# A change to a kernel

A Trainium2 kernel in Tile for eight cores. Each change is traced through the code before it is run; then its result is given, and at the end why.

## The inputs

From the reference program:

~~~python
kernel_name = 'mk_flamingo_gated_d1_seqx_r4_421739'
~~~

The reference program's inputs, by name, type and shape, before any split over the cores:

~~~text
x: bfloat16 [2, 1024, 256]
ctx_1024: bfloat16 [2, 77, 256]
fside_BxS2_0: bfloat16 [2, 77]
g_xattn: bfloat16 [1]
g_ffn: bfloat16 [1]
L0_xattn_Wq: bfloat16 [256, 1024]
L0_xattn_Wk: bfloat16 [256, 1024]
L0_xattn_Wv: bfloat16 [256, 1024]
L0_xattn_Wo: bfloat16 [1024, 256]
L0_ffn_wr: bfloat16 [256, 8]
L0_ffn_br: bfloat16 [8]
L0_ffn_w1: bfloat16 [8, 256, 1024]
L0_ffn_b1: bfloat16 [8, 1024]
L0_ffn_w2: bfloat16 [8, 1024, 256]
L0_ffn_b2: bfloat16 [8, 256]
~~~

## The kernel

This version passes the check below.

~~~python
import concourse.bass as bass
from concourse import mybir
from concourse.libnrt import CoreAddress, get_dma_mask_from_physical
from concourse.masks import make_identity
from concourse.replica_groups import logical_to_physical_core_id
F32 = mybir.dt.float32
BF = mybir.dt.bfloat16
I32 = mybir.dt.int32
F16 = mybir.dt.float16
U32 = mybir.dt.uint32
ALU = mybir.AluOpType
ACT = mybir.ActivationFunctionType
AX = mybir.AxisListType
EPS = 1e-5
def input_shard_spec():
    return {
        "x": ("core_a", ("core_b", "hbm"), None),
        "ctx_1024": ("core_a", None, None),
        "fside_BxS2_0": ("core_a", None),
    }
def kernel(tc, ins, outs):
    nc = tc.nc
    x = ins["x"][0]
    ctx = ins["ctx_1024"][0]
    S = 77
    with tc.sbuf_pool(name="sb", bufs=1) as sb, tc.psum_pool(name="ps", bufs=8) as ps, tc.manual_schedule():
        uid = [0]
        def T(shape, dt, name):
            return sb.tile(shape, dt, name=name)
        zz = T([128, 256], BF, "zz")
        def PB(dt=F32, warm=0):
            uid[0] += 1
            p = ps.tile([128, 512 if dt == F32 else 1024], dt, name=f"ps{uid[0]}", tag="ps")
            o = p[:].bitcast(F32) if dt == BF else p[:]
            for _ in range(warm):
                nc.tensor.matmul(o[:, 0:256], lhsT=zz[:, 0:128], rhs=zz[:], start=True, stop=True)
            return p
        xb = T([128, 2, 256], BF, "xb")
        cb = T([S, 256], BF, "cb")
        Wq = T([128, 2, 1024], BF, "Wq")
        Wk = T([128, 2, 1024], BF, "Wk")
        Wv = T([128, 2, 1024], BF, "Wv")
        Wo = T([128, 8, 256], BF, "Wo")
        W1 = T([128, 8, 2, 1024], BF, "W1")
        W2 = T([128, 8, 8, 256], BF, "W2")
        ind = T([S, 1], BF, "ind")
        wr = T([128, 2, 8], BF, "wr")
        br = T([128, 8], BF, "br")
        b1 = T([8, 1024], BF, "b1")
        b2 = T([8, 256], BF, "b2")
        gx = T([128, 2], BF, "gx")
        nc.sync.dma_start(out=xb[:], in_=x.rearrange("(t p) f -> p t f", p=128))
        nc.scalar.dma_start(out=cb[:], in_=ctx)
        nc.sync.dma_start(out=Wk[:], in_=ins["L0_xattn_Wk"].rearrange("(k p) f -> p k f", p=128))
        wqv = ins["L0_xattn_Wq"].rearrange("(k p) f -> p k f", p=128)
        nc.scalar.dma_start(out=Wq[:, :, 0:512], in_=wqv[:, :, 0:512])
        nc.sync.dma_start(out=Wq[:, :, 512:1024], in_=wqv[:, :, 512:1024])
        nc.sync.dma_start(out=Wv[:], in_=ins["L0_xattn_Wv"].rearrange("(k p) f -> p k f", p=128))
        nc.scalar.preload_act_table(ACT.Exp)
        nc.sync.dma_start(out=ind[:], in_=ins["fside_BxS2_0"][0].rearrange("(p o) -> p o", o=1))
        nc.sync.dma_start(out=wr[:], in_=ins["L0_ffn_wr"].rearrange("(k p) e -> p k e", p=128))
        nc.sync.dma_start(out=br[:], in_=ins["L0_ffn_br"][None, :].to_broadcast([128, 8]))
        nc.sync.dma_start(out=gx[:, 0:1], in_=ins["g_xattn"][None, :].to_broadcast([128, 1]))
        nc.sync.dma_start(out=gx[:, 1:2], in_=ins["g_ffn"][None, :].to_broadcast([128, 1]))
        nc.sync.dma_start(out=Wo[:], in_=ins["L0_xattn_Wo"].rearrange("(j p) f -> p j f", p=128))
        nc.sync.dma_start(out=b1[:], in_=ins["L0_ffn_b1"][:, :])
        nc.sync.dma_start(out=b2[:], in_=ins["L0_ffn_b2"][:, :])
        for e in range(8):
            nc.sync.dma_start(out=W1[:, e], in_=ins["L0_ffn_w1"][e].rearrange("(k p) f -> p k f", p=128))
        for k in range(8):
            for e0, e1 in (((0, 8),) if k < 7 else ((0, 4), (4, 8))):
                nc.sync.dma_start(out=W2[:, e0:e1, k, :], in_=ins["L0_ffn_w2"][e0:e1, k * 128:(k + 1) * 128, :].rearrange("e p h -> p e h"))
        nc.vector.memset(zz[:], 0.0)
        ident = T([128, 128], BF, "ident")
        make_identity(nc, ident[:])
        epsm = T([128, 2], F32, "epsm")
        nc.vector.memset(epsm[:], -0.5)
        nmx = [T([128, 128], BF, f"nmx{i}") for i in range(2)]
        for t in nmx:
            nc.vector.memset(t[:], 0.0)
        vb = [T([S, 8, 65], BF, f"vb{n}") for n in range(2)]
        for t in vb:
            nc.vector.memset(t[:, :, 64:65], 1.0)
        ones = T([128, 128], BF, "ones")
        nc.vector.memset(ones[:], 1.0)
        sel = T([128, 8, S], BF, "sel")
        nc.vector.memset(sel[:], 0.0)
        E8 = T([8, 512], BF, "E8")
        nc.vector.memset(E8[:], 0.0)
        mv1 = T([128, 2, 2], F32, "mv1")
        st1 = T([128, 2, 6], F32, "st1")
        rs1 = T([128, 2], F32, "rs1")
        ve1 = T([128, 2], F32, "ve1")
        for i in range(2):
            nc.vector.bn_stats(out=st1[:, i], in_=xb[:, i])
            nc.vector.bn_aggr(out=mv1[:, i], in_=st1[:, i])
        nc.vector.tensor_scalar(out=ve1[:], in0=mv1[:, :, 1], scalar1=EPS, scalar2=None, op0=ALU.add)
        nc.gpsimd.tensor_tensor(out=rs1[:], in0=ve1[:], in1=epsm[:], op=ALU.pow)
        for s in range(2):
            v = sel[64 * s:64 * s + 64]
            nc.gpsimd.affine_select(out=v, in_=v, pattern=[[-1, 8], [0, S]], compare_op=ALU.not_equal, fill=1.0, base=0, channel_multiplier=1)
        triU = T([128, 128], BF, "triU")
        nc.gpsimd.memset(triU[:], 1.0)
        nc.gpsimd.affine_select(out=triU[:], in_=triU[:], pattern=[[1, 128]], compare_op=ALU.is_gt, fill=0.0, base=0, channel_multiplier=-1)
        iota = T([128, 8, 64], F16, "iota")
        nc.gpsimd.iota(iota[:], [[256, 8], [1, 64]], base=0, channel_multiplier=0, allow_small_or_imprecise_dtypes=True)
        iota8 = T([128, 8], F32, "iota8")
        nc.gpsimd.iota(iota8[:], [[1, 8]], base=0, channel_multiplier=0, allow_small_or_imprecise_dtypes=True)
        base = T([128, 2, 8], BF, "base")
        nc.gpsimd.iota(base[:], [[0, 2], [2, 8]], base=0, channel_multiplier=0, allow_small_or_imprecise_dtypes=True)
        e8v = E8[:].rearrange("p (e c) -> p e c", e=8)
        nc.gpsimd.affine_select(out=e8v, in_=e8v, pattern=[[-1, 8], [0, 64]], compare_op=ALU.not_equal, fill=1.0, base=0, channel_multiplier=1)
        xn = [T([128, 256], BF, f"xn{i}") for i in range(2)]
        xnT = T([128, 2, 256], BF, "xnT")
        cT = T([128, 2, S], BF, "cT")
        pc = PB(BF, 14)
        for k in range(2):
            nc.tensor.transpose(pc[:, k * 80:k * 80 + S], cb[:, k * 128:(k + 1) * 128], ident[0:S, 0:S])
        nc.scalar.copy(out=cT[:], in_=pc[:, 0:160].rearrange("p (k s) -> p k s", k=2)[:, :, 0:S])
        for i in range(2):
            nc.vector.tensor_scalar(out=xn[i][:], in0=xb[:, i], scalar1=mv1[:, i, 0:1], scalar2=rs1[:, i:i + 1], op0=ALU.subtract, op1=ALU.mult)
        qT = [T([128, 2, 256], BF, f"qT{b}") for b in range(4)]
        kT = [T([128, 4, S], BF, f"kT{b}") for b in range(2)]
        for b in range(2):
            p = PB()
            for j in range(4):
                for k in range(2):
                    nc.tensor.matmul(p[:, j * S:j * S + S], lhsT=Wk[:, k, (4 * b + j) * 128:(4 * b + j + 1) * 128], rhs=cT[:, k, :], start=(k == 0), stop=(k == 1))
            nc.scalar.copy(out=kT[b][:].rearrange("p j s -> p (j s)"), in_=p[:, 0:4 * S])
        px = PB(BF)
        for i in range(2):
            for k in range(2):
                nc.tensor.transpose(px[:, k * 256 + i * 128:k * 256 + i * 128 + 128], xn[i][:, k * 128:(k + 1) * 128], ident[:])
        nc.vector.tensor_copy(out=xnT[:], in_=px[:, 0:512].rearrange("p (k t) -> p k t", k=2))
        for b in range(4):
            p = PB()
            for j in range(2):
                for k in range(2):
                    nc.tensor.matmul(p[:, j * 256:j * 256 + 256], lhsT=Wq[:, k, (2 * b + j) * 128:(2 * b + j + 1) * 128], rhs=xnT[:, k, :], start=(k == 0), stop=(k == 1))
            nc.scalar.copy(out=qT[b][:], in_=p[:].rearrange("p (j t) -> p j t", t=256))
        indf = T([S, 1], F32, "indf")
        def vproj(n):
            p = PB()
            for k in range(2):
                nc.tensor.matmul(p[0:S], lhsT=cT[:, k, :], rhs=Wv[:, k, n * 512:(n + 1) * 512], start=(k == 0), stop=(k == 1))
            nc.scalar.activation(vb[n][:, :, 0:64], p[0:S].rearrange("p (h d) -> p h d", d=64), ACT.Copy, scale=indf[:])
        def q_of(i, a, jj, s):
            return qT[2 * a + jj // 2][64 * s:64 * s + 64, jj % 2, i * 128:(i + 1) * 128]
        def k_of(a, jj, s):
            return kT[a][64 * s:64 * s + 64, jj, :]
        nmT = [T([128, 128], BF, f"nmT{i}") for i in range(2)]
        def rowmax(i, a, w=0):
            p = [PB(), PB(F32, w)]
            for jj in range(4):
                for s in range(2):
                    nc.tensor.matmul(p[s][:, jj * S:jj * S + S], lhsT=q_of(i, a, jj, s), rhs=k_of(a, jj, s), start=True, stop=True)
            for s in range(2):
                nc.vector.tensor_reduce(out=nmx[i][:, 64 * s + 4 * a:64 * s + 4 * a + 4], in_=p[s][:, 0:4 * S].rearrange("p (j s) -> p j s", s=S), axis=AX.X, op=ALU.max, negate=True)
        def nmt(i, w=0):
            pt = PB(BF, w)
            nc.tensor.transpose(pt[:, 0:128], nmx[i][:], ident[:])
            nc.scalar.copy(out=nmT[i][:], in_=pt[:, 0:128])
        pT = {(i, a, s): T([S, 4, 128], BF, f"pT{i}{a}{s}") for i in range(2) for a in range(2) for s in range(2)}
        psc = {}
        def score(i, a, w=0):
            psc[i, a] = p = [PB(), PB(F32, w)]
            for jj in range(4):
                for s in range(2):
                    nc.tensor.matmul(p[s][0:S, jj * 128:jj * 128 + 128], lhsT=k_of(a, jj, s), rhs=q_of(i, a, jj, s), start=(jj == 0), stop=False)
        def expo(i, a):
            p = psc[i, a]
            for jj in range(4):
                for s in range(2):
                    r = slice(64 * s, 64 * s + 64)
                    nc.tensor.matmul(p[s][0:S, jj * 128:jj * 128 + 128], lhsT=sel[r, 4 * a + jj, :], rhs=nmT[i][r, :], start=False, stop=(jj == 3))
            for s in range(2):
                nc.scalar.activation(pT[i, a, s][:].rearrange("p j t -> p (j t)"), p[s][0:S], ACT.Exp, scale=0.125)
        cx = {(i, a): T([128, 4, 2, 64], BF, f"cx{i}{a}") for i in range(2) for a in range(2)}
        rc = {(i, a, s): T([128, 4], F32, f"rc{i}{a}{s}") for i in range(2) for a in range(2) for s in range(2)}
        cxT = {(i, a): T([128, 4, 128], BF, f"cxT{i}{a}") for i in range(2) for a in range(2)}
        x2 = [T([128, 256], F32, f"x2{i}") for i in range(2)]
        def pv(i, a, w=0):
            p = [PB(), PB(F32, w)]
            for s in range(2):
                for jj in range(4):
                    nc.tensor.matmul(p[s][:, jj * 65:jj * 65 + 65], lhsT=pT[i, a, s][:, jj, :], rhs=vb[a][:, 2 * jj + s, :], start=True, stop=True)
            v = [p[s][:, 0:260].rearrange("p (h d) -> p h d", d=65) for s in range(2)]
            for s in range(2):
                nc.vector.reciprocal(out=rc[i, a, s][:], in_=v[s][:, :, 64])
            for s in range(2):
                nc.vector.tensor_tensor(out=cx[i, a][:, :, s, :], in0=v[s][:, :, 0:64], in1=rc[i, a, s][:, :, None].to_broadcast([128, 4, 64]), op=ALU.mult)
        def cxt(i, a, copy, w=0):
            pt = PB(BF, w)
            for j in range(4):
                nc.tensor.transpose(pt[:, j * 128:(j + 1) * 128], cx[i, a][:, j].rearrange("p s d -> p (s d)"), ident[:])
            copy(out=cxT[i, a][:].rearrange("p j t -> p (j t)"), in_=pt[:, 0:512])
        def pair(shape, dt, name):
            return [T(shape, dt, f"{name}{i}") for i in range(2)]
        mv, st, rs, ve = pair([128, 2], F32, "mv"), pair([128, 6], F32, "st"), pair([128, 1], F32, "rs"), pair([128, 1], F32, "ve")
        nmr, tsc, sc, m8 = pair([128, 1], F32, "nmr"), pair([128, 8], F32, "tsc"), pair([128, 8], F32, "sc"), pair([128, 8], F32, "m8")
        i8, oh, jk, code = pair([128, 8], U32, "i8"), pair([128, 8], BF, "oh"), pair([128, 8], F32, "jk"), pair([128, 1], F32, "code")
        xh, xl, xn2, P = pair([128, 256], BF, "xh"), pair([128, 256], BF, "xl"), pair([128, 256], BF, "xn2_"), pair([128, 512], BF, "P")
        x2T = pair([128, 2, 128], F32, "x2T")
        cs = T([128, 8], F32, "cs")
        wrf = T([128, 2, 8], F32, "wrf")
        identf = T([128, 128], F32, "identf")
        pw, pu = {}, {}
        def wo(i, a, w=0):
            if a == 0:
                pw[i] = PB(F32, w)
            for j in range(4):
                nc.tensor.matmul(pw[i][:, 0:256], lhsT=cxT[i, a][:, j], rhs=Wo[:, 4 * a + j, :], start=(a == 0 and j == 0), stop=(a == 1 and j == 3))
            if a == 0:
                return
            nc.vector.scalar_tensor_tensor(out=x2[i][:], in0=pw[i][:, 0:256], scalar=tg[:, 0:1], in1=xb[:, i], op0=ALU.mult, op1=ALU.add)
            nc.vector.bn_stats(out=st[i][:], in_=x2[i][:])
            nc.vector.bn_aggr(out=mv[i][:], in_=st[i][:])
            nc.vector.tensor_scalar(out=ve[i][:], in0=mv[i][:, 1:2], scalar1=EPS, scalar2=None, op0=ALU.add)
            nc.gpsimd.tensor_tensor(out=rs[i][:], in0=ve[i][:], in1=epsm[:, 0:1], op=ALU.pow)
        def route_t(i, w=0):
            pt = PB(F32, w)
            for k in range(2):
                nc.tensor.transpose(pt[:, k * 128:(k + 1) * 128], x2[i][:, k * 128:(k + 1) * 128], identf[:])
            nc.scalar.copy(out=x2T[i][:].rearrange("p k t -> p (k t)"), in_=pt[:, 0:256])
        def route_u(i, w=0):
            u = PB(F32, w)
            for k in range(2):
                nc.tensor.matmul(u[:, 0:8], lhsT=x2T[i][:, k], rhs=wrf[:, k, :], start=(k == 0), stop=(k == 1))
            nc.vector.tensor_scalar(out=nmr[i][:], in0=mv[i][:, 0:1], scalar1=rs[i][:], scalar2=-1.0, op0=ALU.mult, op1=ALU.mult)
            nc.vector.scalar_tensor_tensor(out=tsc[i][:], in0=cs[:], scalar=nmr[i][:], in1=br[:], op0=ALU.mult, op1=ALU.add)
            nc.vector.scalar_tensor_tensor(out=sc[i][:], in0=u[:, 0:8], scalar=rs[i][:], in1=tsc[i][:], op0=ALU.mult, op1=ALU.add)
            nc.vector.max_with_indices(m8[i][:], i8[i][:], sc[i][:])
            nc.vector.tensor_scalar(out=oh[i][:], in0=iota8[:], scalar1=i8[i][:, 0:1], scalar2=None, op0=ALU.is_equal)
            nc.scalar.activation(xn2[i][:], x2[i][:], ACT.Identity, bias=nmr[i][:], scale=rs[i][:])
        def route_c(i):
            pu[i] = c = PB()
            nc.tensor.matmul(c[:, 0:8], lhsT=ones[:], rhs=base[:, 0], start=True, stop=False)
            if i:
                nc.tensor.matmul(c[:, 0:8], lhsT=ones[:], rhs=oh[0][:], start=False, stop=False)
            nc.tensor.matmul(c[:, 0:8], lhsT=triU[:], rhs=oh[i][:], start=False, stop=True)
            nc.vector.scalar_tensor_tensor(out=jk[i][:], in0=c[:, 0:8], scalar=1.0, in1=oh[i][:], op0=ALU.mult, op1=ALU.mult, accum_out=code[i][:])
            nc.vector.tensor_scalar(out=P[i][:], in0=iota[:].rearrange("p e c -> p (e c)"), scalar1=code[i][:], scalar2=None, op0=ALU.is_equal)
        rowmax(0, 0, 2)
        score(0, 0)
        rowmax(0, 1)
        score(0, 1)
        nc.scalar.copy(out=indf[:], in_=ind[:])
        nmt(0, 1)
        expo(0, 0)
        rowmax(1, 0)
        expo(0, 1)
        vproj(0)
        rowmax(1, 1)
        vproj(1)
        score(1, 0)
        pv(0, 0)
        score(1, 1)
        nmt(1)
        expo(1, 0)
        pv(0, 1)
        expo(1, 1)
        nc.scalar.preload_act_table(ACT.Gelu)
        tg = T([128, 2], F32, "tg")
        nc.scalar.activation(tg[:], gx[:], ACT.Tanh)
        cxt(0, 0, nc.vector.tensor_copy)
        b1T = T([128, 8, 8], F32, "b1T")
        pb = PB(BF)
        for f in range(8):
            nc.tensor.transpose(pb[:, 8 * f:8 * f + 8], b1[:, f * 128:(f + 1) * 128], ident[0:8, 0:8])
        nc.scalar.copy(out=b1T[:].rearrange("p f e -> p (f e)"), in_=pb[:, 0:64])
        pcs = PB()
        for k in range(2):
            nc.tensor.matmul(pcs[:, 0:8], lhsT=ones[:], rhs=wr[:, k, :], start=(k == 0), stop=(k == 1))
        cxt(0, 1, nc.vector.tensor_copy)
        nc.vector.tensor_copy(out=cs[:], in_=pcs[:, 0:8])
        nc.vector.tensor_copy(out=wrf[:], in_=wr[:])
        nc.vector.tensor_copy(out=identf[:], in_=ident[:])
        wo(0, 0)
        pv(1, 0)
        wo(0, 1)
        cxt(1, 0, nc.scalar.copy)
        pv(1, 1)
        route_t(0)
        wo(1, 0)
        cxt(1, 1, nc.scalar.copy)
        route_u(0)
        wo(1, 1)
        route_c(0)
        route_t(1)
        pg = [PB(), PB()]
        for k in range(2):
            nc.tensor.matmul(pg[k][:], lhsT=xn2[0][:, k * 128:(k + 1) * 128], rhs=P[0][:], start=True, stop=False)
        route_u(1)
        route_c(1)
        for i in range(2):
            nc.scalar.copy(out=xh[i][:], in_=x2[i][:])
        xsT = [[T([128, 256], BF, f"xsT{k}{c}") for c in range(2)] for k in range(2)]
        for k in range(2):
            nc.tensor.matmul(pg[k][:], lhsT=xn2[1][:, k * 128:(k + 1) * 128], rhs=P[1][:], start=False, stop=True)
        for k in range(2):
            nc.scalar.copy(out=xsT[k][0][:], in_=pg[k][:, 0:256])
            nc.vector.tensor_copy(out=xsT[k][1][:], in_=pg[k][:, 256:512])
        PT = T([128, 4, 2, 128], BF, "PT")
        pt = PB(BF)
        for g in range(4):
            for i in range(2):
                nc.tensor.transpose(pt[:, g * 256 + i * 128:g * 256 + i * 128 + 128], P[i][:, g * 128:(g + 1) * 128], ident[:])
        nc.vector.tensor_copy(out=PT[:], in_=pt[:].rearrange("p (g i t) -> p g i t", g=4, i=2))
        hT = [T([128, 512], BF, f"hT{f}") for f in range(8)]
        hp = [T([128, 512], F32, f"hp{f}") for f in range(8)]
        for f in range(8):
            p = PB()
            for e in range(8):
                for k in range(2):
                    nc.tensor.matmul(p[:, 64 * e:64 * e + 64], lhsT=W1[:, e, k, f * 128:(f + 1) * 128], rhs=xsT[k][e // 4][:, 64 * (e % 4):64 * (e % 4) + 64], start=(e == 0 and k == 0), stop=(e == 7 and k == 1))
            nc.vector.tensor_tensor(out=hp[f][:].rearrange("p (e c) -> p e c", e=8), in0=p[:].rearrange("p (e c) -> p e c", e=8), in1=b1T[:, f, :, None].to_broadcast([128, 8, 64]), op=ALU.add)
            nc.scalar.activation(hT[f][:], hp[f][:], ACT.Gelu)
        for i in range(2):
            nc.vector.tensor_tensor(out=xl[i][:], in0=x2[i][:], in1=xh[i][:], op=ALU.subtract)
        yb = [T([128, 256], BF, f"yb{g}") for g in range(4)]
        py = [PB() for g in range(4)]
        for g in range(4):
            nc.tensor.matmul(py[g][:, 0:256], lhsT=E8[:, g * 128:(g + 1) * 128], rhs=b2[:], start=True, stop=False)
        po = [PB(), PB()]
        for k in range(8):
            if k == 6:
                for i in range(2):
                    nc.tensor.matmul(po[i][:, 0:256], lhsT=ident[:], rhs=xh[i][:], start=True, stop=False)
                    nc.tensor.matmul(po[i][:, 0:256], lhsT=ident[:], rhs=xl[i][:], start=False, stop=False)
            for g in range(4):
                for s in range(2):
                    nc.tensor.matmul(py[g][64 * s:64 * s + 64, 0:256], lhsT=hT[k][:, g * 128 + 64 * s:g * 128 + 64 * s + 64], rhs=W2[:, 2 * g + s, k, :], start=False, stop=(k == 7))
        for g in range(4):
            if g % 2:
                nc.vector.tensor_scalar(out=yb[g][:], in0=py[g][:, 0:256], scalar1=tg[:, 1:2], scalar2=None, op0=ALU.mult)
            else:
                nc.scalar.activation(yb[g][:], py[g][:, 0:256], ACT.Copy, scale=tg[:, 1:2])
        fo = [T([128, 256], BF, f"fo{i}") for i in range(2)]
        for g in range(4):
            for i in range(2):
                nc.tensor.matmul(po[i][:, 0:256], lhsT=PT[:, g, i], rhs=yb[g][:], start=False, stop=(g == 3))
        nc.vector.tensor_copy(out=fo[0][:], in_=po[0][:, 0:256])
        nc.scalar.copy(out=fo[1][:], in_=po[1][:, 0:256])
        pieces = [(i, h) for i in range(2) for h in range(2)]
        every = [T([64, 7, 256], BF, f"every{i}{h}") for i, h in pieces]
        for t in every:
            nc.gpsimd.memset(t[:], 0.0)
        ov = outs[0][:, :, :].flatten_outer_dims().rearrange("(r t h p) f -> h p r t f", p=64, t=2, h=2)
        with tc.collective(replica_groups=[list(range(8))], shared_outs=[t[:] for t in every], sems=4) as cc:
            for arm in tc.SwitchCoreId([mybir.EngineType.Pool], n=128):
                rank = arm.logical % 8
                first = logical_to_physical_core_id(arm.logical - rank)
                if rank:
                    to = CoreAddress.from_physical(first)
                    mask = get_dma_mask_from_physical(arm.pa.phys, first)
                    for n, (i, h) in enumerate(pieces):
                        cc.remote_dma(every[n][:, rank - 1], fo[i][64 * h:64 * h + 64, :], remote_sem=cc.sems[n], pid=to.pnc, routing_id=to.rid, dma_engine_mask=mask)
                else:
                    total = sum(bin(get_dma_mask_from_physical(logical_to_physical_core_id(arm.logical + r), arm.pa.phys)).count("1") for r in range(1, 8))
                    cc.wait_entry_barrier(synchronizes=[t[:] for t in every])
                    for n in range(4):
                        cc.wait_inc(cc.sems[n], total, acquire=[every[n][:]])
        for i, h in pieces:
            nc.scalar.dma_start(out=ov[h, :, 0, i], in_=fo[i][64 * h:64 * h + 64, :])
        for n, (i, h) in enumerate(pieces):
            nc.sync.dma_start(out=ov[h, :, 1:8, i], in_=every[n][:])
~~~

## The check

Each version is built for the chip and then run in the instruction-level simulator with its race detector on. The run must end, and the outputs must be finite and agree with the reference within bounds. A version can fail by a data race, a semaphore race, a deadlock, NaN or inf, wrong values, a read of memory that it has not written, or a refusal by the build. The simulator fills memory that was never written with NaN and refuses most reads of bytes that still belong to an earlier tile. Tile gives a tile its slot at its first write; tiles of one tag take their slots in the order in which the code first writes them, while other ready work may be reordered; a deadlock over slots is found when the kernel is built.

## Change 1, to the kernel above

~~~diff
--- before.py
+++ after.py
@@ -35,6 +35,8 @@
             for _ in range(warm):
                 nc.tensor.matmul(o[:, 0:256], lhsT=zz[:, 0:128], rhs=zz[:], start=True, stop=True)
             return p
+        def fill(n):
+            PB(F32, n)
         xb = T([128, 2, 256], BF, "xb")
         cb = T([S, 256], BF, "cb")
         Wq = T([128, 2, 1024], BF, "Wq")
@@ -73,8 +75,6 @@
         nc.vector.memset(zz[:], 0.0)
         ident = T([128, 128], BF, "ident")
         make_identity(nc, ident[:])
-        epsm = T([128, 2], F32, "epsm")
-        nc.vector.memset(epsm[:], -0.5)
         nmx = [T([128, 128], BF, f"nmx{i}") for i in range(2)]
         for t in nmx:
             nc.vector.memset(t[:], 0.0)
@@ -90,12 +90,11 @@
         mv1 = T([128, 2, 2], F32, "mv1")
         st1 = T([128, 2, 6], F32, "st1")
         rs1 = T([128, 2], F32, "rs1")
-        ve1 = T([128, 2], F32, "ve1")
         for i in range(2):
             nc.vector.bn_stats(out=st1[:, i], in_=xb[:, i])
+        for i in range(2):
             nc.vector.bn_aggr(out=mv1[:, i], in_=st1[:, i])
-        nc.vector.tensor_scalar(out=ve1[:], in0=mv1[:, :, 1], scalar1=EPS, scalar2=None, op0=ALU.add)
-        nc.gpsimd.tensor_tensor(out=rs1[:], in0=ve1[:], in1=epsm[:], op=ALU.pow)
+        nc.gpsimd.tensor_scalar(out=rs1[:], in0=mv1[:, :, 1], scalar1=EPS, scalar2=-0.5, op0=ALU.add, op1=ALU.pow)
         for s in range(2):
             v = sel[64 * s:64 * s + 64]
             nc.gpsimd.affine_select(out=v, in_=v, pattern=[[-1, 8], [0, S]], compare_op=ALU.not_equal, fill=1.0, base=0, channel_multiplier=1)
@@ -143,7 +142,11 @@
             p = PB()
             for k in range(2):
                 nc.tensor.matmul(p[0:S], lhsT=cT[:, k, :], rhs=Wv[:, k, n * 512:(n + 1) * 512], start=(k == 0), stop=(k == 1))
-            nc.scalar.activation(vb[n][:, :, 0:64], p[0:S].rearrange("p (h d) -> p h d", d=64), ACT.Copy, scale=indf[:])
+            v = p[0:S].rearrange("p (h d) -> p h d", d=64)
+            if n:
+                nc.vector.tensor_scalar(out=vb[n][:, :, 0:64], in0=v, scalar1=indf[:], scalar2=None, op0=ALU.mult)
+            else:
+                nc.scalar.activation(vb[n][:, :, 0:64], v, ACT.Copy, scale=indf[:])
         def q_of(i, a, jj, s):
             return qT[2 * a + jj // 2][64 * s:64 * s + 64, jj % 2, i * 128:(i + 1) * 128]
         def k_of(a, jj, s):
@@ -196,7 +199,7 @@
             copy(out=cxT[i, a][:].rearrange("p j t -> p (j t)"), in_=pt[:, 0:512])
         def pair(shape, dt, name):
             return [T(shape, dt, f"{name}{i}") for i in range(2)]
-        mv, st, rs, ve = pair([128, 2], F32, "mv"), pair([128, 6], F32, "st"), pair([128, 1], F32, "rs"), pair([128, 1], F32, "ve")
+        mv, st, rs = pair([128, 2], F32, "mv"), pair([128, 6], F32, "st"), pair([128, 1], F32, "rs")
         nmr, tsc, sc, m8 = pair([128, 1], F32, "nmr"), pair([128, 8], F32, "tsc"), pair([128, 8], F32, "sc"), pair([128, 8], F32, "m8")
         i8, oh, jk, code = pair([128, 8], U32, "i8"), pair([128, 8], BF, "oh"), pair([128, 8], F32, "jk"), pair([128, 1], F32, "code")
         xh, xl, xn2, P = pair([128, 256], BF, "xh"), pair([128, 256], BF, "xl"), pair([128, 256], BF, "xn2_"), pair([128, 512], BF, "P")
@@ -204,6 +207,8 @@
         cs = T([128, 8], F32, "cs")
         wrf = T([128, 2, 8], F32, "wrf")
         identf = T([128, 128], F32, "identf")
+        nc.gpsimd.tensor_copy(out=identf[:], in_=ident[:])
+        nc.gpsimd.tensor_copy(out=wrf[:], in_=wr[:])
         pw, pu = {}, {}
         def wo(i, a, w=0):
             if a == 0:
@@ -215,8 +220,7 @@
             nc.vector.scalar_tensor_tensor(out=x2[i][:], in0=pw[i][:, 0:256], scalar=tg[:, 0:1], in1=xb[:, i], op0=ALU.mult, op1=ALU.add)
             nc.vector.bn_stats(out=st[i][:], in_=x2[i][:])
             nc.vector.bn_aggr(out=mv[i][:], in_=st[i][:])
-            nc.vector.tensor_scalar(out=ve[i][:], in0=mv[i][:, 1:2], scalar1=EPS, scalar2=None, op0=ALU.add)
-            nc.gpsimd.tensor_tensor(out=rs[i][:], in0=ve[i][:], in1=epsm[:, 0:1], op=ALU.pow)
+            nc.gpsimd.tensor_scalar(out=rs[i][:], in0=mv[i][:, 1:2], scalar1=EPS, scalar2=-0.5, op0=ALU.add, op1=ALU.pow)
         def route_t(i, w=0):
             pt = PB(F32, w)
             for k in range(2):
@@ -240,18 +244,20 @@
             nc.tensor.matmul(c[:, 0:8], lhsT=triU[:], rhs=oh[i][:], start=False, stop=True)
             nc.vector.scalar_tensor_tensor(out=jk[i][:], in0=c[:, 0:8], scalar=1.0, in1=oh[i][:], op0=ALU.mult, op1=ALU.mult, accum_out=code[i][:])
             nc.vector.tensor_scalar(out=P[i][:], in0=iota[:].rearrange("p e c -> p (e c)"), scalar1=code[i][:], scalar2=None, op0=ALU.is_equal)
-        rowmax(0, 0, 2)
+        nc.scalar.copy(out=indf[:], in_=ind[:])
+        tg = T([128, 2], F32, "tg")
+        nc.scalar.activation(tg[:], gx[:], ACT.Tanh)
+        rowmax(0, 0)
+        rowmax(0, 1)
+        vproj(0)
         score(0, 0)
-        rowmax(0, 1)
+        nmt(0, 1)
+        vproj(1)
+        expo(0, 0)
         score(0, 1)
-        nc.scalar.copy(out=indf[:], in_=ind[:])
-        nmt(0, 1)
-        expo(0, 0)
+        expo(0, 1)
         rowmax(1, 0)
-        expo(0, 1)
-        vproj(0)
         rowmax(1, 1)
-        vproj(1)
         score(1, 0)
         pv(0, 0)
         score(1, 1)
@@ -259,39 +265,38 @@
         expo(1, 0)
         pv(0, 1)
         expo(1, 1)
+        cxt(0, 0, nc.vector.tensor_copy, 1)
         nc.scalar.preload_act_table(ACT.Gelu)
-        tg = T([128, 2], F32, "tg")
-        nc.scalar.activation(tg[:], gx[:], ACT.Tanh)
-        cxt(0, 0, nc.vector.tensor_copy)
+        pcs = PB()
+        for k in range(2):
+            nc.tensor.matmul(pcs[:, 0:8], lhsT=ones[:], rhs=wr[:, k, :], start=(k == 0), stop=(k == 1))
+        cxt(0, 1, nc.vector.tensor_copy, 1)
+        wo(0, 0)
+        pv(1, 0)
+        nc.vector.tensor_copy(out=cs[:], in_=pcs[:, 0:8])
+        wo(0, 1)
         b1T = T([128, 8, 8], F32, "b1T")
         pb = PB(BF)
         for f in range(8):
             nc.tensor.transpose(pb[:, 8 * f:8 * f + 8], b1[:, f * 128:(f + 1) * 128], ident[0:8, 0:8])
+        cxt(1, 0, nc.scalar.copy)
+        route_t(0)
         nc.scalar.copy(out=b1T[:].rearrange("p f e -> p (f e)"), in_=pb[:, 0:64])
-        pcs = PB()
-        for k in range(2):
-            nc.tensor.matmul(pcs[:, 0:8], lhsT=ones[:], rhs=wr[:, k, :], start=(k == 0), stop=(k == 1))
-        cxt(0, 1, nc.vector.tensor_copy)
-        nc.vector.tensor_copy(out=cs[:], in_=pcs[:, 0:8])
-        nc.vector.tensor_copy(out=wrf[:], in_=wr[:])
-        nc.vector.tensor_copy(out=identf[:], in_=ident[:])
-        wo(0, 0)
-        pv(1, 0)
-        wo(0, 1)
-        cxt(1, 0, nc.scalar.copy)
         pv(1, 1)
-        route_t(0)
         wo(1, 0)
+        route_u(0)
         cxt(1, 1, nc.scalar.copy)
-        route_u(0)
+        route_c(0)
         wo(1, 1)
-        route_c(0)
+        fill(2)
         route_t(1)
         pg = [PB(), PB()]
         for k in range(2):
             nc.tensor.matmul(pg[k][:], lhsT=xn2[0][:, k * 128:(k + 1) * 128], rhs=P[0][:], start=True, stop=False)
         route_u(1)
+        fill(3)
         route_c(1)
+        fill(4)
         for i in range(2):
             nc.scalar.copy(out=xh[i][:], in_=x2[i][:])
         xsT = [[T([128, 256], BF, f"xsT{k}{c}") for c in range(2)] for k in range(2)]
@@ -335,32 +340,29 @@
                 nc.vector.tensor_scalar(out=yb[g][:], in0=py[g][:, 0:256], scalar1=tg[:, 1:2], scalar2=None, op0=ALU.mult)
             else:
                 nc.scalar.activation(yb[g][:], py[g][:, 0:256], ACT.Copy, scale=tg[:, 1:2])
-        fo = [T([128, 256], BF, f"fo{i}") for i in range(2)]
+        every = [T([128, 8, 256], BF, f"every{i}") for i in range(2)]
+        fo = [every[i][:, 0] for i in range(2)]
         for g in range(4):
             for i in range(2):
                 nc.tensor.matmul(po[i][:, 0:256], lhsT=PT[:, g, i], rhs=yb[g][:], start=False, stop=(g == 3))
-        nc.vector.tensor_copy(out=fo[0][:], in_=po[0][:, 0:256])
-        nc.scalar.copy(out=fo[1][:], in_=po[1][:, 0:256])
-        pieces = [(i, h) for i in range(2) for h in range(2)]
-        every = [T([64, 7, 256], BF, f"every{i}{h}") for i, h in pieces]
-        for t in every:
-            nc.gpsimd.memset(t[:], 0.0)
-        ov = outs[0][:, :, :].flatten_outer_dims().rearrange("(r t h p) f -> h p r t f", p=64, t=2, h=2)
-        with tc.collective(replica_groups=[list(range(8))], shared_outs=[t[:] for t in every], sems=4) as cc:
+        nc.vector.tensor_copy(out=fo[0], in_=po[0][:, 0:256])
+        nc.scalar.copy(out=fo[1], in_=po[1][:, 0:256])
+        for i in range(2):
+            nc.gpsimd.memset(every[i][:, 1:8], 0.0)
+        ov = outs[0][:, :, :].flatten_outer_dims().rearrange("(r t p) f -> p r t f", p=128, t=2)
+        with tc.collective(replica_groups=[list(range(8))], shared_outs=[t[:] for t in every], sems=2) as cc:
             for arm in tc.SwitchCoreId([mybir.EngineType.Pool], n=128):
                 rank = arm.logical % 8
                 first = logical_to_physical_core_id(arm.logical - rank)
                 if rank:
                     to = CoreAddress.from_physical(first)
                     mask = get_dma_mask_from_physical(arm.pa.phys, first)
-                    for n, (i, h) in enumerate(pieces):
-                        cc.remote_dma(every[n][:, rank - 1], fo[i][64 * h:64 * h + 64, :], remote_sem=cc.sems[n], pid=to.pnc, routing_id=to.rid, dma_engine_mask=mask)
+                    for i in range(2):
+                        cc.remote_dma(every[i][:, rank], fo[i], remote_sem=cc.sems[i], pid=to.pnc, routing_id=to.rid, dma_engine_mask=mask)
                 else:
                     total = sum(bin(get_dma_mask_from_physical(logical_to_physical_core_id(arm.logical + r), arm.pa.phys)).count("1") for r in range(1, 8))
                     cc.wait_entry_barrier(synchronizes=[t[:] for t in every])
-                    for n in range(4):
-                        cc.wait_inc(cc.sems[n], total, acquire=[every[n][:]])
-        for i, h in pieces:
-            nc.scalar.dma_start(out=ov[h, :, 0, i], in_=fo[i][64 * h:64 * h + 64, :])
-        for n, (i, h) in enumerate(pieces):
-            nc.sync.dma_start(out=ov[h, :, 1:8, i], in_=every[n][:])
+                    for i in range(2):
+                        cc.wait_inc(cc.sems[i], total, acquire=[every[i][:]])
+        for i in range(2):
+            (nc.scalar if i else nc.sync).dma_start(out=ov[:, :, i], in_=every[i][:])
~~~

### Trace

1. The diff, in order:
- `fill(n)`: takes one PSUM tile of tag `ps` and writes it with n matmuls from `zz`.
- `epsm`, `ve1` and `ve` go. `rs1` and `rs[i]` now come from one GpSimd `tensor_scalar` (add EPS, pow -0.5). `bn_aggr` moves to a second loop.
- `vproj(1)` evacuates on VectorE.
- `identf` and `wrf` are written by GpSimd, earlier.
- `indf` and `tg` move ahead of `rowmax(0, 0)`; the attention calls are reordered.
- `pcs`, `b1T` and the routing calls are reordered, with `fill(2)`, `fill(3)` and `fill(4)` added.
- `fo` becomes slot 0 of `every[i]`, now two `[128, 8, 256]` tiles. Semaphores go from 4 to 2, and the output DMAs change.

2. Normalisation. `bn_aggr(out=mv1[:, i], in_=st1[:, i])` now follows both `bn_stats`, which write all of `st1`. The GpSimd op reads `mv1[:, :, 1]`, shape [128, 2], and writes `rs1` [128, 2], all SBUF. The Trainium skill bars GpSimd from PSUM only, and no PSUM operand is present. The value is (var + EPS)^-0.5, as before. `epsm` was read only in the two removed `pow` lines, as `ve1` and `ve` were, so no dangling name remains.

3. `vproj(1)`. `in0=v` is PSUM partitions 0 to 76, 512 fp32 columns, one bank. `scalar1=indf[:]` is fp32 SBUF [77, 1], and the output `vb[1][:, :, 0:64]` is bf16 in SBUF. One PSUM tensor input is legal on VectorE. `indf` is written by the ScalarE copy before any `vproj` call, and Tile orders that across engines. Column 64 of `vb` still comes from the memset. Legal and initialised.

4. Moved producers. `identf` reads `ident`, complete since `make_identity`; `wrf` reads `wr` after its DMA. First readers are `route_t(0)` and `route_u(0)`, both later. `tg` comes before `wo(0, 1)`, which reads `tg[:, 0:1]`, and its input `gx` has both columns loaded. `cs` is copied after `pv(1, 0)` and first read in `route_u(0)`. `b1T` is copied before the expert loop. Could Tanh run under the wrong table? It now precedes the Exp calls, and the ScalarE table set `exp_and_others` contains tanh per the Trainium skill, so it sits in the right set.

5. Can the order strand PSUM slots? Number the tiles from `rowmax(0, 0)`: rowmax 0-3, vproj(0) 4, score(0,0) 5-6, nmt 7, vproj(1) 8, score(0,1) 9-10, rowmax 11-14, score(1,0) 15-16, pv(0,0) 17-18, score(1,1) 19-20, nmt 21, pv(0,1) 22-23. The long-lived ones are the scores. Tile 23 would need 15 under the strictest eight-deep reuse; `expo(1, 0)` stands before `pv(0, 1)` and finishes 15. Tile 13 needs 5, finished by `expo(0, 0)`. Tile 17 needs 9, finished by `expo(0, 1)`. From a pool of free slots the demand is looser still.

6. Second half: cxt 24, pcs 25, cxt 26, pw0 27, pv 28-29, pb 30, cxt 31, route_t 32, pv 33-34, pw1 35, u0 36, cxt 37, c0 38, fill 39, route_t 40, pg 41-42, u1 43, fill 44, c1 45, fill 46, pt 47. Tile 33 needs pcs, whose `cs` copy precedes `wo(0, 1)`. Tile 35 needs pw0, read in `wo(0, 1)`. Tile 38 needs pb, copied before `pv(1, 1)`. Tile 43 needs pw1, read in `wo(1, 1)`. The `hT` tiles are 48-55, with 49 and 50 needing pg, already copied to `xsT`. py 56-59 and po 60-61 need 48-53, each read by its `hp` add. No wait points forward.

7. Could in-order engines close a cycle anyway? ScalarE has the cxt(1,0) copy, x2T[0], b1T, xn2[0], the cxt(1,1) copy, then x2T[1]. xn2[0] needs `nmr[0]` from VectorE, which needs `mv[0]` and `rs[0]`. The latter comes from GpSimd, whose queue holds only earlier work before it (constants, `rs1` and the copies to `identf` and `wrf`). The cxt(1,1) transposes need VectorE's pv(1,1), issued before `route_u(0)`'s VectorE work. `route_c(0)` on TensorE needs `oh[0]`, which depends only on u0 and earlier. `wo(1, 1)` then needs the cxT copy, behind xn2[0] and nothing later. All edges point backwards.

8. `fill` and accumulation bits. Does a fill's `start=True` disturb the open `pg` group? Two live tiles hold separate banks, and the zero region is the single 2 KiB bank, by the Trainium skill's PSUM page. The next tenant's groups begin with `start=True`, so the leftover bits get cleared. `zz` is zeroed long before, and nothing reads the fill tile. In `cxt(..., 1)` the warm matmul writes 256 fp32 columns of the same bank before the bf16 transposes, which overwrite the 512 bf16 columns read. Score's later jj columns still rely on the jj=0 clear of quadrants 0-2, which covers 77 partitions.

9. Collective. Does the shared tile let an incoming write hit `fo`? Rank r writes `every[i][:, rank]`, r = 1 to 7, while core 0's local result is in slot 0: disjoint. Core 0's `memset(every[i][:, 1:8])` must precede arrivals; `shared_outs=[t[:] for t in every]` names both tiles whole, and the slot-0 copies fall under it too. A sender reads `fo[i]`, written by VectorE or ScalarE; the read through `every[i][:, 0]` overlaps those bytes, so Tile tracks it. Nobody writes a sender's own tile remotely.

10. Semaphores. Each sender issues one DMA per i on `cc.sems[i]`; core 0 waits for `total`, the sum of mask popcounts over r = 1 to 7. One DMA per sender per semaphore held before for each of the four pieces, so the formula still matches. `acquire=[every[i][:]]` covers the tile that the final DMA reads.

11. Output. `"(r t p) f -> p r t f"` sends row r*256 + t*128 + p to ov[p, r, t]. `ov[:, :, i]` is [128, 8, 256], the shape of `every[i]`; slot r is rank r and i is the token block. Earlier row r*256 + t*128 + h*64 + p gives the same layout. All eight slots are written on every core, by copy or by memset, so no NaN is read. Space falls: two 4096-byte tiles replace four of 3584 and two of 512 bytes per partition.

12. Weighing: the riskiest new access is `fo` inside a shared output tile, read by the senders while core 0 receives. It closes by slot disjointness and by the whole-tile `shared_outs` and `acquire`. No fault was found on any schedule, so the forecast is that the version passes, with some doubt left over the builder's handling of a source inside a shared output.

Verdict before the run: it passes the check (chance of passing: 87 in 100).

### Result

The version was refused by the build.

~~~text
AssertionError: tensor_scalar on nc.gpsimd: op0=add and op1=pow must each be one of bypass, add, subtract, mult, max, min, is_equal, is_gt, is_ge, is_le, is_lt, the Pool engine's TENSOR_SCALAR op set (neuron-cc: NCC_IXCG966 "Instruction engine check failed (Pool)"; a bit-vector op pair is a Vector-engine-only form there, NCC_IBIR766). not_equal and the bit-vector ops run on nc.vector.tensor_scalar; divide, pow, mod and abs_max on neither engine's tensor_scalar
~~~

## Trying a fix

The message refuses a `tensor_scalar` on `nc.gpsimd` with `op0=add` and `op1=pow`. `add` is in the Pool engine's printed set; `pow` is not, and the message says that neither engine's `tensor_scalar` takes it, so moving the fused line to VectorE would fail as well. Change 1 set this off by folding the add of `EPS` and the power -0.5 into one instruction for `rs1`. The same slip stands in `wo`, for `rs[i]`. The kernel before the change passed with a VectorE add followed by `nc.gpsimd.tensor_tensor(..., op=ALU.pow)` against `epsm`. A repair in this form has to supply the sum and the exponent as tensors at both places, so `ve1`, `ve` and `epsm` return. A Pool add would suit the set too, but the VectorE add is the form already accepted here.

~~~diff
--- before.py
+++ after.py
@@ -76,4 +76,6 @@
         ident = T([128, 128], BF, "ident")
         make_identity(nc, ident[:])
+        epsm = T([128, 2], F32, "epsm")
+        nc.vector.memset(epsm[:], -0.5)
         nmx = [T([128, 128], BF, f"nmx{i}") for i in range(2)]
         for t in nmx:
@@ -91,9 +93,11 @@
         st1 = T([128, 2, 6], F32, "st1")
         rs1 = T([128, 2], F32, "rs1")
+        ve1 = T([128, 2], F32, "ve1")
         for i in range(2):
             nc.vector.bn_stats(out=st1[:, i], in_=xb[:, i])
         for i in range(2):
             nc.vector.bn_aggr(out=mv1[:, i], in_=st1[:, i])
-        nc.gpsimd.tensor_scalar(out=rs1[:], in0=mv1[:, :, 1], scalar1=EPS, scalar2=-0.5, op0=ALU.add, op1=ALU.pow)
+        nc.vector.tensor_scalar(out=ve1[:], in0=mv1[:, :, 1], scalar1=EPS, scalar2=None, op0=ALU.add)
+        nc.gpsimd.tensor_tensor(out=rs1[:], in0=ve1[:], in1=epsm[:], op=ALU.pow)
         for s in range(2):
             v = sel[64 * s:64 * s + 64]
@@ -200,5 +204,5 @@
         def pair(shape, dt, name):
             return [T(shape, dt, f"{name}{i}") for i in range(2)]
-        mv, st, rs = pair([128, 2], F32, "mv"), pair([128, 6], F32, "st"), pair([128, 1], F32, "rs")
+        mv, st, rs, ve = pair([128, 2], F32, "mv"), pair([128, 6], F32, "st"), pair([128, 1], F32, "rs"), pair([128, 1], F32, "ve")
         nmr, tsc, sc, m8 = pair([128, 1], F32, "nmr"), pair([128, 8], F32, "tsc"), pair([128, 8], F32, "sc"), pair([128, 8], F32, "m8")
         i8, oh, jk, code = pair([128, 8], U32, "i8"), pair([128, 8], BF, "oh"), pair([128, 8], F32, "jk"), pair([128, 1], F32, "code")
@@ -221,5 +225,6 @@
             nc.vector.bn_stats(out=st[i][:], in_=x2[i][:])
             nc.vector.bn_aggr(out=mv[i][:], in_=st[i][:])
-            nc.gpsimd.tensor_scalar(out=rs[i][:], in0=mv[i][:, 1:2], scalar1=EPS, scalar2=-0.5, op0=ALU.add, op1=ALU.pow)
+            nc.vector.tensor_scalar(out=ve[i][:], in0=mv[i][:, 1:2], scalar1=EPS, scalar2=None, op0=ALU.add)
+            nc.gpsimd.tensor_tensor(out=rs[i][:], in0=ve[i][:], in1=epsm[:, 0:1], op=ALU.pow)
         def route_t(i, w=0):
             pt = PB(F32, w)
~~~

Both refused instructions become pairs that the build accepted before the change, with the same operands and values. The four returning tiles hold 24 bytes of data per partition, and the change freed 7168 bytes. The added VectorE work waits only on `bn_aggr` for its data, so no backward edge appears. The remaining risk is a second fault hidden by the early refusal, most likely in the collective, where `fo[i]` is now a source inside a shared output; that weighs more than the patch. Chance of passing: 84 in 100.

The patched version passed the check.

The run confirms that both pairs build and that no further fault was hidden, within the check; the patched version was not run on a chip. The patch cures the fault by giving up the fusion, and both add lines are back on VectorE; the try's Pool add stays untested. The try wrote "Both refused instructions", but the message reports one refusal; that the other line would be refused too follows from its same pair of ops. "The added VectorE work waits only on `bn_aggr`" fits the inputs of the adds, while the `epsm` memset waits for no statistic. The feared fault in the collective did not show.

## Why change 1 failed

The set of ops belongs to one instruction on one engine, and that rule comes from the build's message. Likely the `rs1` line raised the error, since the code reaches it first; the message does not say. Before the change these lines were protected by keeping the power in GpSimd's `tensor_tensor` and leaving a lone add in `tensor_scalar`.

On a chip. The build refuses this version, so no program exists and nothing reaches a chip.

The trace in hindsight. Step 2 went wrong. It tested the new GpSimd op for memory ("no PSUM operand is present"), shape and value, and did not ask whether the instruction takes `ALU.pow`. Its words "bars GpSimd from PSUM only" state a rule about memory and settle nothing about ALU ops. The printed passing code gave a warning: it kept `epsm`, `ve1` and a separate VectorE add to reach `nc.gpsimd.tensor_tensor` with `op=ALU.pow`, although a fused form would have been shorter. The diff deletes exactly that detour, twice.

Step 12 then named the `fo` slot inside `every[i]` as the riskiest access. The patched version leaves that layout as it was, and the check accepted it.

To carry over. When a change fuses two instructions into one or moves an ALU op to another instruction, check that this engine's form of this instruction takes each op; `pow` accepted by GpSimd's `tensor_tensor` says nothing of its `tensor_scalar`.
